# A change to a kernel

A Trainium2 kernel in raw Bass. Each change is traced through the code before it is run; then its result is given, and at the end why.

## The inputs

From the reference program:

~~~python
kernel_name = 'mk_gnn_resnorm_d2_gnn_r32_1cd0ec'
~~~

The reference program's inputs, by name, type and shape:

~~~text
x: float32 [3125, 128]
src: int32 [100000]
dst: int32 [100000]
edge_weight: float32 [100000]
L0_gnn_Ws: float32 [2, 128, 128]
L0_gnn_bs: float32 [2, 128]
L0_gnn_Wn: float32 [2, 128, 128]
L0_gnn_bn: float32 [2, 128]
L0_gnn_Wa: float32 [2, 256]
L0_gnn_ba: float32 [2]
L0_gnn_gamma: float32 [2, 128]
L0_gnn_beta: float32 [2, 128]
L1_gnn_kernel: float32 [128, 128]
L1_gnn_bias: float32 [128]
~~~

## The kernel

This version passes the check below. Parts that the changes do not touch are left out, as marked.

~~~python
from contextlib import ExitStack
import concourse.bass as bass
from concourse import mybir
ALU = mybir.AluOpType
ACT = mybir.ActivationFunctionType
AX = mybir.AxisListType
F32 = mybir.dt.float32
F16 = mybir.dt.float16
BF16 = mybir.dt.bfloat16
I32 = mybir.dt.int32
I16 = mybir.dt.int16
U8 = mybir.dt.uint8
EPS_NORM = 1e-5
EPS_SCORE = 1e-6
SCALE = float(1 << 15)
BOUND = (60000.0 + 4095.0 / 256) / SCALE
ROUND = float(3 << 22)
def gnn_kernel(nc, x, src, dst, edge_weight, Ws, bs, Wn, bn, Wa, ba, gamma, beta, kernel1, bias1, out):
    N, D = x.shape
    E = src.shape[0]
    L = Ws.shape[0]
    P = 125
    T = N // P
# ... lines 24 to 26 left out
    PER_BANK = 4
    BANKFULS = -(-T // PER_BANK)
    NW = D + 2
    ONE, B = D, D + 1
    WIN = 2
    GW = 25
    KEYS = WIN * T
    COLS = -(-N // (WIN * P))
    GROUPS = -(-N // (WIN * GW))
    SLOTS = 128
    HV = 128
# ... lines 38 to 41 left out
    SPLIT = [(0, 9), (9, 17), (17, 25)]
    CW = COLS * P * WIN
    GC = GW * WIN
    JT = 5
    JC = JT * P
    NJ = T // JT
    READY = [-(-(j + 1) * JC // GC) for j in range(NJ)]
    RING = 4
    def span(q):
        return range(q * PER_BANK, min(T, (q + 1) * PER_BANK))
    CHUNKS = L * NJ
    STEPS = [(c, r) for c in range(NJ) for r in range(T)]
    EARLY = 5 * PER_BANK
    STEPS += [(c, r) for rs in (range(EARLY), range(EARLY, T)) for c in (NJ, NJ + 1) for r in rs]
    STEPS += [(c, r) for c in range(NJ + 2, CHUNKS) for r in range(T)]
# ... lines 57 to 63 stand in the diff
        n = READY[j + 1] - READY[j]
        for k in range(n):
            COUNT_AT[READY[j] + k] = j * T + int((k + 0.5) * 22 / n)
    def pieces_of(q, l):
# ... lines 68 to 70 left out
    PIECES, NODE_AT, PIECE_BANK = [], [], []
# ... lines 72 to 79 left out
    for q, at in ((0, 46), (1, 71), (2, 96)):
        for k, kind in enumerate(pieces_of(q, 1)):
            place(at + 2 * k + (k > 0), (kind, q, 1), 7)
    for q, at in ((3, 119), (5, 146)):
        for k, kind in enumerate(pieces_of(q, 1)):
            for r in (q, q + 1):
                if kind in pieces_of(r, 1):
                    place(at + 2 * k + (k > 0) + r - q, (kind, r, 1), (7, 6, 5, 4)[(2 * k + r - q) % 4])
# ... lines 88 to 96 stand in the diff
    def by_scalar(piece):
        return piece[0] in ("turn", "logit", "last", "parts")
    PIECE_NO = {p: i for i, p in enumerate(PIECES)}
    def copied_count(piece):
        scalar = by_scalar(piece)
        return sum(by_scalar(p) == scalar for p in PIECES[:PIECE_NO[piece] + 1])
    V_PARTS = [(3, "den"), (4, "sums"), (9, "residual"), (10, "stats"), (11, "spread"), (17, "gamma"), (18, "beta")]
    V_OUTER = [(19, "again"), (20, "stats2"), (21, "spread2"), (24, "norm2")]
    S_PARTS = [(7, "gelu"), (15, "norm")]
    def parts_after(n, table, outer=()):
# ... lines 107 to 112 left out
    with ExitStack() as ctx:
        def sb(name, shape, dt=F32):
            return ctx.enter_context(nc.sbuf_tensor(name, shape, dt))
        def sem(name):
            return ctx.enter_context(nc.semaphore(name))
        ps = ctx.enter_context(nc.psum_tensor("ps", [128, 8, 512], F32))
        xs = sb("xs", [P, T, D])
        xa = sb("xa", [128, T * D])
        nb = sb("nb", [128, T * NW])
# ... lines 122 to 125 left out
        wpairs = sb("weight_pairs", [128, COLS * 5 * GW, 2, 2], F16)
        hot = sb("hot", [128, 2 * GW * (HV + KEYS)], F16)
# ... lines 128 to 151 left out
        hcur = sb("hcur", [P, 2, 2, D])
# ... lines 153 to 167 left out
        accT = xa[:, 0:N]
        accum = xa[0:P, 0:T * D].rearrange("p (t d) -> p t d", d=D)
        NB = [a[0:P, 0:T * NW].rearrange("p (t d) -> p t d", d=NW) for a in (nb, nb2)]
        KW = nb[:, 0:2 * KEYS * GW].bitcast(F16).rearrange("q (s w j k) -> q s w j k", s=2, w=GW, j=2)
# ... lines 172 to 178 stand in the diff
        flat = arena[:]
        class Carve:
            def __init__(self):
                self.at = 0
            def __call__(self, parts, n):
# ... lines 184 to 196 left out
        both_e = cut(P, K)
        parts_e = cut(P, K).bitcast(F16).rearrange("p (k j) -> p k j", j=2)
        above = cut(P, (COLS * P + 1) // 2).bitcast(F16)[:, 0:COLS * P]
        rise = cut(P, (T + 2) // 2).bitcast(F16)[:, 0:T + 1]
# ... lines 201 to 207 stand in the diff
        cut = Carve()
        src_i = cut(P, K).bitcast(I32)
        dst_i = cut(P, K).bitcast(I32)
# ... lines 211 to 286 left out
        A_hot = sem("C_onehots_ready")
        A_bank = sem("C_banks_ready")
        A_ev = sem("C_banks_copied")
        B_s = sem("scores_ready")
        B_p = sem("counted_scores_ready")
        B_mm = sem("attention_steps_done")
        B_ev = sem("sums_copied")
        pre_gelu = sem("pre_gelu_ready")
        gelu_ok = sem("gelu_ready")
        spread_ok = sem("deviations_ready")
        spread2_ok = sem("outer_deviations_ready")
        aggr_ok = sem("means_and_variances_ready")
        root_ok = sem("inverse_roots_ready")
        norm_ok = sem("rows_normalised")
        new_x = sem("features_ready")
        v_chain = sem("vector_chain_of_chunks")
# ... lines 303 to 309 stand in the diff
        C_ev = sem("W_banks_copied")
        C_t = sem("W_transposes_ready")
        C_tev = sem("W_transposes_copied")
        C_h = sem("h_rows_copied")
        C_o = sem("out_products_ready")
        C_add = sem("out_products_added")
# ... lines 316 to 337 left out
        tiles = "(t p) d -> p t d"
        ROWS = ((0, 112), (112, P))
# ... lines 340 to 343 left out
        PART_HALVES = ((0, 8), (8, COLS))
# ... lines 345 to 365 left out
        LAST_G = GROUPS - 5 * LAST
        FREE_A, FREE_AEV = 4, 3
        FREE_B = RING
        FREE_C, FREE_CEV, FREE_T, FREE_TEV, FREE_O, FREE_ADD = 4, 3, 14, 2, 7, 7
        BUILD_BANK = (4, 5, 6)
# ... lines 371 to 378 stand in the diff
                column(i * 2 + 4, 0, 5, 3)
            for s in range(3 + 2 * ((LAST - 3) // 2), LAST):
                column(s, s % 2, 5, 3)
            column(LAST, LAST % 2, LAST_G, 3)
        def behind_items(ks):
# ... lines 384 to 398 left out
        def products_in(ng, g):
            at, found = -1, []
            for kind, a, b in column_items(ng):
                if kind == "build":
                    at = a
# ... lines 404 to 411 left out
        def general_loads(sp, l):
            if l == 0:
                sp.wait_ge(A_ev, 3 * READY[0] + FREE_AEV)
                sp.dma_start(src_i, src.rearrange("(p k) -> p k", k=K)).then_inc(g_in, 16)
# ... lines 416 to 422 stand in the diff
                sp.dma_start(a_table.rearrange("(o n) d -> o (n d)", o=1), ab[0:1, 0:N]).then_inc(tab, 16)
            else:
                wait_units(sp, units_by(L))
                sp.dma_start(h_table.rearrange(tiles, p=P), so[:]).then_inc(tab, 16)
            sp.wait_ge(tab, 32 * (l + 1) if l < L else 32 * L + 16)
        @block.sync
        def _(sp):
            by_k = "(p k) -> p k"
            for r0, r1 in ROWS:
                sp.dma_start(dst_e[r0:r1], dst.rearrange(by_k, k=K)[r0:r1]).then_inc(dst_in, 16)
            for r0, r1 in ((0, 112), (112, P - 1)):
                sp.dma_start(prev_e[1 + r0:1 + r1], dst[0:E - K].rearrange(by_k, k=K)[r0:r1]).then_inc(dst_in, 16)
            for r0, r1 in ROWS:
                sp.dma_start(src_e[r0:r1], src.rearrange(by_k, k=K)[r0:r1]).then_inc(src_in, 16)
            sp.wait_ge(src_in, 32)
            for r0, r1 in ROWS:
                sp.dma_start(xs[r0:r1], x.rearrange(tiles, p=P)[r0:r1]).then_inc(xs_in, 16)
            for r0, r1 in ROWS:
                sp.dma_start(wgt_e[r0:r1], edge_weight.rearrange(by_k, k=K)[r0:r1]).then_inc(wgt_in, 16)
# ... lines 442 to 446 left out
                sp.dma_start(gam[:, l, :], gamma[l].partition_broadcast(P)).then_inc(w_in[1], 16)
                sp.dma_start(bet[:, l, :], beta[l].partition_broadcast(P)).then_inc(w_in[1], 16)
            sp.dma_start(kern[:], kernel1).then_inc(w_in[1], 16)
# ... lines 450 to 462 stand in the diff
            for q in range(BANKFULS):
                t = span(q)
                sp.wait_ge(fin_ok, q + 1)
                for r0, r1 in ROWS:
                    sp.dma_start(out.rearrange(tiles, p=P)[r0:r1, t.start:t.stop, :], so[r0:r1, t.start:t.stop, :]).then_inc(out_ok, 16)
            sp.wait_ge(out_ok, 32 * BANKFULS)
# ... lines 469 to 476 left out
        def _(pool):
# ... lines 478 to 482 left out
            nc.gpsimd.iota(iota16[:], pattern=[[1, HV]], base=0, channel_multiplier=0, allow_small_or_imprecise_dtypes=True).then_inc(reps, 1)
            nc.gpsimd.memset(minus_mid[:], -(KEYS - 1) / 2).then_inc(half_ok, 1)
            nc.gpsimd.memset(minus_half[:], -0.5).then_inc(half_ok, 1)
            nc.gpsimd.memset(limit[:], KEYS * KEYS / 4).then_inc(half_ok, 1)
            pool.wait_ge(z_out, 32)
            pool.wait_ge(bidx_ok, 1)
            for c in range(COLS):
                pool.indirect_dma_start(near_z[:, c, :] if c < NEAR else far_z[:, c - NEAR, :], None, z_words,
                                        bass.IndirectOffsetOnAxis(bidx[:, c:c + 1], 0)).then_inc(near_in if c < NEAR else far_in, 16)
            pool.wait_ge(w_out, 32)
            for c in range(COLS):
                pool.indirect_dma_start(parts_w[:, c, :], None, w_words,
                                        bass.IndirectOffsetOnAxis(bidx[:, c:c + 1], 0)).then_inc(parts_in, 16)
            pool.wait_ge(half_ok, 3)
            fast = is_fast(pool)
            with pool.If(fast == 1):
                k = 0
                for n in range(NSTEPS + 1):
                    parts = parts_after(n, V_PARTS, V_OUTER) if n < NSTEPS else [("spread", CHUNKS - 1), ("spread2", CHUNKS - 1)]
# ... lines 502 to 505 left out
                for q in range(BANKFULS):
                    spread(pool, k + q, q % 2, len(span(q))).then_inc(y_ok, 1)
            with pool.If(fast == 0):
                uses = 0
                for l in range(PASSES):
                    pool.wait_ge(tab, 32 * (l + 1) if l < L else 32 * L + 16)
                    with pool.Fori(0, K) as k:
                        pool.wait_ge(g_idx[l], k * 2 + 2)
                        pool.wait_ge(g_msg[l], k + 1)
                        pool.sem_inc(g_go[l], 1)
                        if l < L:
                            pool.indirect_dma_start(rows, None, node_table, bass.IndirectOffsetOnAxis(gidx, 0)).then_inc(g_rows[l], 16)
                            pool.indirect_dma_start(a_dst, None, a_table, bass.IndirectOffsetOnAxis(aidx, 0)).then_inc(g_rows[l], 16)
                        else:
                            pool.indirect_dma_start(rows[:, 0:D], None, h_table, bass.IndirectOffsetOnAxis(gidx, 0)).then_inc(g_rows[l], 16)
# ... lines 521 to 523 left out
                for q in range(BANKFULS):
                    spread(pool, uses + q, q % 2, len(span(q))).then_inc(y_ok, 1)
        def wait_copied(eng, piece):
            eng.wait_ge(pc_sa if by_scalar(piece) else pc_sv, copied_count(piece))
        def count_group(pe, G):
            slot = G % 2
            pe.wait_ge(A_hot, G + 1)
            for i, (w0, w1) in enumerate(SPLIT):
                pe.wait_ge(A_ev, G * 3 + (i + 1))
                for w in range(w0, w1):
                    last = pe.matmul(ps[:, 4 + i, (w - w0) * KEYS:(w - w0 + 1) * KEYS], HI[:, slot, w, :],
                                     KEY[:, slot, w, :], start=True, stop=True)
                last.then_inc(A_bank, 1)
        def attention_step(pe, n):
            c, r = STEPS[n]
            nbl = NB[c // NJ]
            if n == FIRST_STEP[c]:
# ... lines 541 to 552 stand in the diff
            for k in range(JT):
                last = pe.matmul(ps[0:P, SUM_BANK[c] + k // 3, (k % 3) * (D + 1):(k % 3 + 1) * (D + 1)],
                                 SC[n % RING][:, k * P:(k + 1) * P], nbl[:, r, 0:D + 1],
                                 start=(r == 0 and k % 3 == 0), stop=False, skip_group_check=True)
            last.then_inc(B_mm, 1)
        def unit(pe, i):
# ... lines 559 to 579 left out
            else:
                c0, c1 = l
# ... lines 582 to 588 left out
        def bank_free(pe, i):
            b = PIECE_BANK[i]
            before = [k for k in range(i) if PIECE_BANK[k] == b]
            if before:
                wait_copied(pe, PIECES[before[-1]])
            elif b in BUILD_BANK:
                pe.wait_ge(A_ev, 3 * GROUPS + FREE_AEV)
        def piece(pe, i):
# ... lines 597 to 599 left out
            if kind == "turn":
                pe.wait_ge(new_x, (l - 1) * NJ + t[-1] // JT + 1)
                for k in t:
                    last = pe.transpose(ps[:, b, (k - t[0]) * P:(k - t[0] + 1) * P], xs[:, k, :], ident[0:P, 0:P])
            elif l:
                wait_copied(pe, ("turn", q, l))
# ... lines 606 to 612 left out
            if kind == "parts":
                if q == 0:
                    pe.wait_ge(parts_in, 16 * COLS)
                c0, c1 = PART_HALVES[q % 2]
# ... lines 617 to 627 left out
            if kind == "self":
                for m, k in enumerate(t[2:]):
                    last = pe.matmul(ps[0:P, b, m * D:(m + 1) * D], xT[:, k * P:(k + 1) * P], wideS[:, l, :], start=True, stop=True)
            if kind == "last":
# ... lines 632 to 644 stand in the diff
                for i, at in enumerate(NODE_AT):
# ... lines 646 to 663 stand in the diff
                for r in span(q):
                    last = pe.transpose(ps[0:P, bank, (r % PER_BANK) * P:(r % PER_BANK + 1) * P],
                                        W[par][:, r, k * P:(k + 1) * P], ident[0:P, 0:P])
                last.then_inc(C_t, 1)
            def product(sp, par, q, ks, turned):
                pe.wait_ge(C_tev, turned)
                if q == 0:
                    pe.wait_ge(C_h, sp + 1)
                pe.wait_ge(C_add, sp * 7 + (FREE_ADD + (q - 2 if q >= 3 else (0, -2, -1)[q])))
                n = len(span(q)) * P
                for k in range(ks):
                    last = pe.matmul(ps[:, OUT_BANK[q % 3], 0:n], hcur[:, par, k, :],
                                     WT[k][:, q * PER_BANK:q * PER_BANK + len(span(q)), :].rearrange("p r c -> p (r c)"),
                                     start=(k == 0), stop=(k == ks - 1))
                last.then_inc(C_o, 1)
# ... lines 679 to 694 stand in the diff
            pe.wait_ge(pc_sa, copied_count(("last", BANKFULS - 1, 2)))
            columns_loop(pe, column)
            def back(q):
                pe.wait_ge(C_add, LAST * 7 + q + 1 + FREE_ADD)
                if q == 0:
                    pe.wait_ge(C_ev, LAST * 15 + 3 * LAST_G + FREE_CEV)
                elif q >= 3:
# ... lines 702 to 714 left out
        def general_products(pe, l):
# ... lines 716 to 724 left out
            pe.sem_inc(g_used[l], 1)
# ... lines 726 to 729 left out
        def _(pe):
# ... lines 731 to 764 left out
            pe.sem_inc(A_bank, FREE_A)
# ... lines 766 to 789 left out
        def turned(q):
            t = span(q)
            return xT[:, t.start * P:t.stop * P]
        def bank_of_turned(q):
            return ps[:, q % 4, 0:len(span(q)) * P]
        def count_copies(act, G):
# ... lines 796 to 803 stand in the diff
            if l and r % PER_BANK == 0:
                wait_copied(act, ("mixed", r // PER_BANK, 1))
            if l and r == 0:
                wait_copied(act, ("logit", ((j + 1) * JT - 1) // PER_BANK, 1))
            act.wait_ge(B_mm, n + 1)
            nc.scalar.activation(SC[n % RING], ab[:, j * JC:(j + 1) * JC], ACT.Sigmoid, bias=NB[l][:, r, B:B + 1]).then_inc(B_s, 1)
        def scalar_part(act, kind, c):
            l, j = c // NJ, c % NJ
            if kind == "gelu":
                act.wait_ge(pre_gelu, c + 1)
                u = accum[:, j * JT:(j + 1) * JT, :]
                nc.scalar.activation(u, u, ACT.Gelu).then_inc(gelu_ok, 1)
                return
            act.wait_ge(spread_ok, c + 1)
            for k in range(JT):
                t = j * JT + k
                last = nc.scalar.activation(xs[:, t, :], xs[:, t, :], ACT.Identity, bias=nmr[:, c % 2, k:k + 1], scale=rstd[:, c % 2, k:k + 1])
            last.then_inc(norm_ok, 1)
        def copy_unit(act, i):
# ... lines 823 to 827 left out
            if kind == "last":
                t = span(q)
                nc.scalar.copy(so[:, t.start:t.stop, :], ps[0:P, b, 0:len(t) * D].rearrange("p (t d) -> p t d", d=D)).then_inc(un_sa, 1)
            elif kind == "logit":
                n = len(span(q)) * P
                nc.scalar.activation(ab[:, q * PER_BANK * P:q * PER_BANK * P + n], ps[0:P, b, 0:n], ACT.Identity, bias=ba_b[:, l:l + 1]).then_inc(un_sa, 1)
# ... lines 834 to 840 left out
        def copy_piece(act, i):
# ... lines 842 to 844 left out
            if kind == "parts":
                copy_edges(b, 0, 2 + q // 2, *PART_HALVES[q % 2]).then_inc(pc_sa, 1)
            elif kind == "turn":
                nc.scalar.copy(xT[:, t[0] * P:t[0] * P + n], ps[:, b, 0:n]).then_inc(pc_sa, 1)
            elif kind == "logit":
                nc.scalar.activation(ab[:, t[0] * P:t[0] * P + n], ps[0:P, b, 0:n], ACT.Identity, bias=ba_b[:, l:l + 1]).then_inc(pc_sa, 1)
            else:
# ... lines 852 to 859 stand in the diff
                for kind, c in parts_after(n, S_PARTS):
                    scalar_part(act, kind, c)
                for i, at in enumerate(NODE_AT):
# ... lines 863 to 919 stand in the diff
        def output_rows(act):
            for q in range(BANKFULS):
                act.wait_ge(y_ok, q + 1)
                for k, t in enumerate(span(q)):
                    last = nc.scalar.activation(so[:, t, :], so[:, t, :], ACT.Identity, bias=nmr[:, q % 2, k:k + 1], scale=rstd[:, q % 2, k:k + 1])
                last.then_inc(fin_ok, 1)
        @block.scalar
        def _(act):
            act.dma_start(wideN[:, 0, 0:D], Wn[0]).then_inc(w_in[0], 16)
            act.dma_start(wa2[:, 0, :], Wa[0, D:2 * D].partition_broadcast(D)).then_inc(w_in[0], 16)
            act.dma_start(wa1[:, 0:1], Wa[0, 0:D].unsqueeze(1)).then_inc(w_in[0], 16)
            for r0, r1 in ROWS:
                act.dma_start(biasN[r0:r1, 0, 0:D], bn[0].partition_broadcast(r1 - r0)).then_inc(w_in[0], 16)
            act.dma_start(ba_b[:, 0:1], ba[0:1].partition_broadcast(P)).then_inc(w_in[0], 16)
            act.dma_start(wideS[:, 0, :], Ws[0]).then_inc(w_in[0], 16)
            for r0, r1 in ROWS:
                act.dma_start(biasS[r0:r1, 0, :], bs[0].partition_broadcast(r1 - r0)).then_inc(w_in[0], 16)
            by_rows = "(p b) w -> p (b w)"
            act.wait_ge(z_ok, 1)
            for r0, r1 in ROWS:
                act.dma_start(z_table.rearrange(by_rows, b=T)[r0:r1], both_e[r0:r1]).then_inc(z_out, 16)
            act.dma_start(wideN[:, 1, 0:D], Wn[1]).then_inc(wide1_in, 16)
            act.dma_start(wa2[:, 1, :], Wa[1, D:2 * D].partition_broadcast(D)).then_inc(wide1_in, 16)
            act.dma_start(wa1[:, 1:2], Wa[1, 0:D].unsqueeze(1)).then_inc(wide1_in, 16)
            for r0, r1 in ROWS:
                act.dma_start(biasN[r0:r1, 1, 0:D], bn[1].partition_broadcast(r1 - r0)).then_inc(wide1_in, 16)
            def features_copied(l):
                for q in range(1, BANKFULS, 2):
                    act.wait_ge(xt_ps, l * BANKFULS + q + 1)
                    nc.scalar.copy(turned(q), bank_of_turned(q)).then_inc(xt_sa, 1)
            features_copied(0)
            act.wait_ge(bound_ok, 1)
            nc.scalar.activation(parts_e[:, :, 0], bounded, ACT.Copy, scale=SCALE).then_inc(parts_ok, 1)
            act.wait_ge(rest_ok, 1)
            nc.scalar.copy(parts_e[:, :, 1], rest).then_inc(parts_ok, 1)
            act.wait_ge(parts_ok, 2)
            for r0, r1 in ROWS:
                act.dma_start(w_table.rearrange(by_rows, b=T)[r0:r1], parts_e.rearrange("p k j -> p (k j)").bitcast(F32)[r0:r1]).then_inc(w_out, 16)
# ... lines 958 to 996 left out
            with act.If(fast == 0):
                for l in range(PASSES):
# ... lines 999 to 1002 left out
                    if l < L:
# ... lines 1004 to 1006 left out
                        for j in range(NJ):
                            act.wait_ge(g_pre, l * NJ + j + 1)
# ... lines 1009 to 1011 left out
        def onehot_of(to, a, G, n):
            at = pairs[:, a, 2 * GW * G:2 * GW * (G + 1)] if isinstance(G, int) else pairs[:, a, bass.ds(G * (2 * GW), 2 * GW)]
            return nc.vector.tensor_tensor(to.rearrange("q w (v u) -> q w v u", u=2),
                                           at.rearrange("q (w u) -> q w u", u=2).unsqueeze(2).to_broadcast([128, GW, n // 2, 2]),
                                           iota16[:, 0:n].rearrange("q (v u) -> q v u", u=2).unsqueeze(1).to_broadcast([128, GW, n // 2, 2]),
                                           ALU.is_equal)
        def count_onehots(dve, G):
            dve.wait_ge(A_bank, G * 3 + 1)
            onehot_of(HI[:, G % 2], 0, G, HV)
            onehot_of(KEY[:, G % 2], 1, G, KEYS).then_inc(A_hot, 1)
        def product(dve, n):
            c, r = STEPS[n]
            j = c % NJ
# ... lines 1025 to 1031 stand in the diff
            marks[0] += 1
        def marked(dve):
            dve.wait_ge(v_chain, marks[0])
        def sums_of(c):
            parts = []
# ... lines 1037 to 1040 left out
        def vector_part(dve, kind, c):
            l, j = c // NJ, c % NJ
            t0 = j * JT
            y, u = xs[:, t0:t0 + JT, :], accum[:, t0:t0 + JT, :]
            if kind == "den":
                dve.wait_ge(B_mm, END[c] + FREE_B)
# ... lines 1047 to 1050 left out
            elif kind == "sums":
                marked(dve)
                if l == 0:
                    dve.wait_ge(pc_sv, copied_count(("self", (t0 + JT - 1) // PER_BANK, 0)))
                else:
                    dve.wait_ge(pc_sv, copied_count(("mixed" if j == NJ - 1 else "self", min((t0 + JT - 1) // PER_BANK, BANKFULS - 1), 1)))
                for sums, scores, t, n in sums_of(c):
                    for k in range(n):
                        last = nc.vector.scalar_tensor_tensor(accum[:, t + k, :], sums[:, k, :], den[:, t + k:t + k + 1], so[:, t + k, :],
                                                              ALU.mult, ALU.add)
                last.then_inc(pre_gelu, 1)
                dve.sem_inc(B_ev, 1)
            elif kind == "residual":
                dve.wait_ge(gelu_ok, c + 1)
                dve.wait_ge(xs_in, 32)
                mark(nc.vector.tensor_tensor(y, y, u, ALU.add))
            elif kind in ("stats", "stats2"):
                marked(dve)
                for k in range(JT):
# ... lines 1070 to 1076 left out
            elif kind == "norm2":
                dve.wait_ge(spread2_ok, c - NJ + 1)
                for k in range(JT):
                    last = nc.vector.tensor_scalar(y[:, k, :], y[:, k, :], mv[:, c % 2, k, 0:1], rstd[:, c % 2, k:k + 1], ALU.subtract, ALU.mult)
                last.then_inc(new_x, 1)
# ... lines 1082 to 1084 left out
            elif kind == "beta":
                marked(dve)
                last = nc.vector.tensor_tensor(y, y, bet[:, l, :].unsqueeze(1).to_broadcast([P, JT, D]), ALU.add)
                if l == 0:
                    last.then_inc(new_x, 1)
                else:
# ... lines 1091 to 1098 stand in the diff
            mark(last)
            marked(dve)
            nc.vector.tensor_scalar(veps[:, b, 0:n], mv[:, b, 0:n, 1], EPS_NORM, None, ALU.add)
            nc.vector.tensor_scalar(nmean[:, b, 0:n], mv[:, b, 0:n, 0], -1.0, None, ALU.mult).then_inc(aggr_ok, 1)
        def copy_products(dve, i):
# ... lines 1104 to 1116 left out
            elif kind == "mixed":
                wide(0, t[-1], 1)
                last = own(NW, t[0], min(2, len(t)))
# ... lines 1120 to 1131 stand in the diff
                    if at + 2 == n and not by_scalar(PIECES[i]):
                        copy_products(dve, i)
        def output_of(dve, q, sums, mark, marked):
            t, n = span(q), len(span(q))
# ... lines 1136 to 1142 left out
            if q >= 2:
                dve.wait_ge(fin_ok, q - 1)
            aggregate(dve, q % 2, n, mark, marked)
        def last_onehots(dve):
# ... lines 1147 to 1160 stand in the diff
                dve.wait_ge(C_o, sp * 7 + (q + 1 + FREE_O))
                dve.wait_ge(C_add, sp * 7 + (q + 1))
                nc.vector.tensor_tensor(part, part, ps[:, OUT_BANK[q % 3], 0:n], ALU.add).then_inc(C_add, 1)
            def column(s, par, ng, behind):
                for g in range(ng):
                    build(s * 5 + g, (par + g) % 2)
                    if g and behind > 1:
                        for q in products_in(ng, g - 1):
                            add(s - 1, q)
                    if g == 0 and behind > 2:
                        for q in products_in(5, 4):
                            add(s - 2, q)
# ... lines 1173 to 1202 left out
        def general_sums(dve, l):
# ... lines 1204 to 1233 left out
            with dve.Fori(0, K) as k:
                nc.vector.tensor_copy(gidx, g_i[:, bass.ds(k, 1)]).then_inc(g_idx[l], 1)
                nc.vector.tensor_copy(aidx, dst_i[:, bass.ds(k, 1)]).then_inc(g_idx[l], 1)
                dve.wait_ge(g_used[l], k + 1)
                nc.vector.tensor_scalar(oh_row, iota_f[0:P, 0:P], row[:, bass.ds(k, 1)], None, ALU.is_equal).then_inc(g_hot[l], 1)
                nc.vector.tensor_scalar(oh_blk, iota_f[0:P, 0:T], blk[:, bass.ds(k, 1)], None, ALU.is_equal).then_inc(g_hot[l], 1)
                dve.wait_ge(g_hot[l], k * 2 + 2)
                nc.vector.tensor_tensor(onehot, oh_row.unsqueeze(1).to_broadcast([P, T, P]), oh_blk.unsqueeze(2).to_broadcast([P, T, P]),
                                        ALU.mult).then_inc(g_oh[l], 1)
                if l < L:
                    dve.wait_ge(g_score[l], k + 1)
                    nc.vector.tensor_scalar(oh_s, oh_blk, score, None, ALU.mult)
                    nc.vector.tensor_scalar(msg, rows[:, 0:D], score, None, ALU.mult).then_inc(g_msg[l], 1)
                else:
                    dve.wait_ge(g_rows[l], k * 16 + 16)
                    nc.vector.tensor_scalar(msg, rows[:, 0:D], wgt[:, bass.ds(k, 1)], None, ALU.mult).then_inc(g_msg[l], 1)
            dve.wait_ge(g_used[l], K + 1)
            if l == L:
                for q in range(BANKFULS):
                    n = len(span(q))
                    sums = ps[0:P, q, 0:n * D].rearrange("p (t d) -> p t d", d=D)
# ... lines 1255 to 1262 left out
            for j in range(NJ):
                y, u = xs[:, j * JT:(j + 1) * JT, :], accum[:, j * JT:(j + 1) * JT, :]
                link(nc.vector.tensor_tensor(u, u, den[:, j * JT:(j + 1) * JT].unsqueeze(2).to_broadcast([P, JT, D]), ALU.mult))
                nc.vector.tensor_tensor(u, u, so[:, j * JT:(j + 1) * JT, :], ALU.add).then_inc(g_pre, 1)
                dve.wait_ge(g_gelu, l * NJ + j + 1)
                dve.wait_ge(xs_in, 32)
                link(nc.vector.tensor_tensor(y, y, u, ALU.add))
                link(normalise(j))
# ... lines 1271 to 1277 stand in the diff
        g_steps = [0]
        g_spreads = [0]
        @block.vector
        def _(dve):
# ... lines 1282 to 1299 left out
            nc.vector.scalar_tensor_tensor(both_e, dst_e, float(N), src_e, ALU.mult, ALU.add).then_inc(z_ok, 1)
# ... lines 1301 to 1306 left out
            dve.sem_inc(consts, 1)
# ... lines 1308 to 1313 left out
            nc.vector.tensor_scalar(bidx[:], bidx_f[:], float(LASTB), float(BLOCK), ALU.min, ALU.mult).then_inc(bidx_ok, 1)
# ... lines 1315 to 1326 left out
            def copy_units(units):
                for kind, q, l in units:
# ... lines 1329 to 1332 left out
                    if kind == "wide":
                        t0, n, m, to, bias = 3 * q, min(3, T - 3 * q), NW, NB[0], biasN
                    else:
                        t0, n, m, to, bias = q * PER_BANK, len(span(q)), D, so, biasS
# ... lines 1337 to 1400 left out
~~~

## The check

Each version is built for the chip and then run in the instruction-level simulator with its race detector on. The run must end, and the outputs must be finite and agree with the reference within bounds. A version can fail by a data race, a semaphore race, a deadlock, NaN or inf, wrong values, a read of memory that it has not written, or a refusal by the build. The simulator fills memory that was never written with NaN and refuses most reads of bytes that still belong to an earlier tile. The race detector takes semaphore waits and drains, with what follows from them, as order. Queue order serves between TensorE's matmuls and transposes, except in the row-tile case below; on another engine it does not order a compute instruction's write after an earlier compute instruction's read, whatever the distance. It also counts as data races, when nothing orders them, two engines on one PSUM bank and 32-partition quadrant, reads included; two matmuls from different row tiles of one tiling mode into one bank and quadrant; and two Pool instructions in which different Q7 cores both read or both write the same 16 partitions, the cores being counted from each operand's start partition. A wait on an engine's compute instruction covers its earlier compute instructions. Most reads of SBUF or PSUM bytes last written under another tensor's name are refused, padding included.

## Change 1, to the kernel above

~~~diff
--- before.py
+++ after.py
@@ -57,7 +57,7 @@
     NSTEPS = len(STEPS)
     FIRST_STEP = [min(n for n, s in enumerate(STEPS) if s[0] == c) for c in range(CHUNKS)]
     END = [max(n for n, s in enumerate(STEPS) if s[0] == c) + 1 for c in range(CHUNKS)]
-    SUM_BANK = [0, 2, 0, 2, 0, 2, 0, 4, 0, 2]
+    SUM_BANK = [0, 2, 0, 2, 0, 2, 0, 2, 0, 2]
     STEP_OF = {s: n for n, s in enumerate(STEPS)}
     COUNT_AT = {}
     for j in range(NJ - 1):
@@ -88,9 +88,13 @@
     for q, at in ((0, 196), (1, 202), (2, 226)):
         place(at, ("turn", q, 2), 7)
         place(at + 3, ("last", q, 2), 7)
-    ENDING = [("sums", CHUNKS - 1), ("build", 0), ("turn", 3, 2), ("residual", CHUNKS - 1), ("build", 1), ("last", 3, 2),
-              ("outer", CHUNKS - 1), ("build", 2), ("again", CHUNKS - 1), ("turn", 4, 2), ("last", 4, 2), ("build", 3), ("turn", 5, 2), ("last", 5, 2),
-              ("build", 4), ("turn", 6, 2), ("last", 6, 2)]
+    KEY_STEP = (128, 150, 186, 204, 224)
+    BUILD_STEP = (177, 179, 193, 211, 231)
+    ENDING = [("sums", CHUNKS - 1), ("column", 0), ("column", 1), ("gelu", CHUNKS - 1), ("product", 0), ("build", 5), ("column", 2), ("product", 1),
+              ("residual", CHUNKS - 1), ("turn", 3, 2), ("last", 3, 2), ("column", 3), ("product", 2), ("norm", CHUNKS - 1), ("build", 6),
+              ("column", 4), ("product", 3), ("outer", CHUNKS - 1), ("turn", 4, 2), ("last", 4, 2), ("column", 5), ("product", 4), ("build", 7),
+              ("again", CHUNKS - 1), ("column", 6), ("turn", 5, 2), ("last", 5, 2), ("product", 5), ("build", 8), ("turn", 6, 2), ("last", 6, 2),
+              ("product", 6), ("build", 9)]
     for item in ENDING:
         if item[0] in ("turn", "last"):
             place(NSTEPS, item, 7)
@@ -172,7 +176,6 @@
         HI = hot[:, 0:2 * GW * HV].rearrange("q (s w v) -> q s w v", s=2, v=HV)
         KEY = hot[:, 2 * GW * HV:].rearrange("q (s w v) -> q s w v", s=2, v=KEYS)
         x_in = hot[:].bitcast(F32)[0:P, 0:T * D].rearrange("p (t d) -> p t d", d=D)
-        x_tail = nb[0:P, 2 * KEYS * GW:2 * KEYS * GW + JC // P * D].rearrange("p (t d) -> p t d", d=D)
         ident16 = score_bufs[:, 0:64].bitcast(BF16)
         identh = nb2[:, 2 * COLS * SLOTS - NEAR * SLOTS:2 * COLS * SLOTS - NEAR * SLOTS + 64].bitcast(F16)
         SC = [score_bufs[:, j * JC:(j + 1) * JC] for j in range(RING)]
@@ -201,7 +204,17 @@
         halves = cut(P, 2 * T).rearrange("p (a b) -> p a b", a=2)
         near_q = cut(P, NEAR * SLOTS).rearrange("p (c e) -> p c e", c=NEAR)
         below = cut(P, COLS * T).rearrange("p (c b) -> p c b", b=T)
-        C = flat[0:P, 0:-(-T * CW // 4)].bitcast(U8)[:, 0:T * CW].rearrange("p (r c) -> p r c", r=T)
+        C_WORDS = -(-T * JC // 4)
+        C_WIDE = [JC] * (NJ - 1) + [GROUPS * GC - (NJ - 1) * JC]
+        counts = [flat[0:P, j * C_WORDS:j * C_WORDS + -(-T * w // 4)].bitcast(U8)[:, 0:T * w].rearrange("p (r c) -> p r c", r=T)
+                  for j, w in enumerate(C_WIDE)]
+        spare = (NJ - 1) * C_WORDS + -(-T * C_WIDE[-1] // 4)
+        assert spare + JT * D <= 20352
+        slot1 = GW * HV // 2
+        x_of = [hot[:].bitcast(F32)[0:P, slot1:slot1 + JT * D], hot[:].bitcast(F32)[0:P, slot1 + JT * D:slot1 + 2 * JT * D],
+                flat[0:P, spare:spare + JT * D], hot[:].bitcast(F32)[0:P, slot1:slot1 + JT * D],
+                nb[0:P, 2 * KEYS * GW:2 * KEYS * GW + JT * D]]
+        x_of = [v.rearrange("p (t d) -> p t d", d=D) for v in x_of]
         cut = Carve()
         W = [cut(P, T * 2 * P).rearrange("p (r c) -> p r c", r=T) for _ in range(2)]
         WT = [cut(P, T * P).rearrange("p (r q) -> p r q", r=T) for _ in range(2)]
@@ -303,7 +316,8 @@
         pc_ps = sem("pieces_ready")
         pc_sv = sem("pieces_copied_by_vector")
         pc_sa = sem("pieces_copied_by_scalar")
-        x0_in = sem("input_reloaded")
+        x0_in = [sem(f"input_reloaded{j}") for j in range(NJ)]
+        again_ok = sem("first_outer_residual_done")
         C_hot = sem("W_onehots_ready")
         C_key = sem("W_keys_ready")
         C_bank = sem("W_banks_ready")
@@ -371,8 +385,8 @@
         TURN_BANK = (0, 1)
         OUT_BANK = (7, 2, 3)
         BACK_BANK = (4, 5, 6)
+        FIRST_BANK = (2, 3)
         def columns_loop(eng, column):
-            column(1, 1, 5, 1)
             column(2, 0, 5, 2)
             with eng.Fori(0, (LAST - 3) // 2) as i:
                 column(i * 2 + 3, 1, 5, 3)
@@ -416,7 +430,7 @@
                 sp.dma_start(dst_i, dst.rearrange("(p k) -> p k", k=K)).then_inc(g_in, 16)
                 sp.dma_start(wgt, edge_weight.rearrange("(p k) -> p k", k=K)).then_inc(g_in, 16)
                 sp.dma_start(bias_rows, bias1.partition_broadcast(P)).then_inc(g_in, 16)
-                sp.dma_start(x_in, x.rearrange(tiles, p=P)).then_inc(x0_in, 16)
+                sp.dma_start(x_in, x.rearrange(tiles, p=P)).then_inc(x0_in[0], 16)
             if l < L:
                 wait_units(sp, units_by(l))
                 sp.dma_start(node_table.rearrange(tiles, p=P), NB[0]).then_inc(tab, 16)
@@ -450,13 +464,17 @@
             sp.dma_start(bi1[:], bias1.unsqueeze(1)).then_inc(w_in[1], 16)
             fast = is_fast(sp)
             with sp.If(fast == 1):
-                sp.wait_ge(A_bank, 3 * GROUPS + FREE_A)
-                early = T - JT
-                for r0, r1 in ROWS:
-                    sp.dma_start(x_in[r0:r1, 0:early, :], x.rearrange(tiles, p=P)[r0:r1, 0:early, :]).then_inc(x0_in, 16)
+                def reload(j):
+                    for r0, r1 in ROWS:
+                        sp.dma_start(x_of[j][r0:r1], x.rearrange(tiles, p=P)[r0:r1, j * JT:(j + 1) * JT, :]).then_inc(x0_in[j], 16)
+                reload(2)
                 sp.wait_ge(B_mm, END[NJ - 1] + FREE_B)
-                for r0, r1 in ROWS:
-                    sp.dma_start(x_tail[r0:r1], x.rearrange(tiles, p=P)[r0:r1, early:T, :]).then_inc(x0_in, 16)
+                reload(4)
+                sp.wait_ge(C_bank, 3 * 2 + FREE_C)
+                reload(0)
+                reload(1)
+                sp.wait_ge(again_ok, 1)
+                reload(3)
             with sp.If(fast == 0):
                 for l in range(PASSES):
                     general_loads(sp, l)
@@ -541,12 +559,6 @@
                 before = [b for b in range(c) if SUM_BANK[b] == SUM_BANK[c]]
                 if before:
                     pe.wait_ge(B_ev, before[-1] + 1)
-                if SUM_BANK[c] == 4:
-                    for i, p in enumerate(PIECES):
-                        if PIECE_BANK[i] in (4, 5):
-                            last_of = p
-                    pe.wait_ge(pc_sv, copied_count(("mixed", BANKFULS - 1, 1)))
-                    pe.wait_ge(pc_sa, copied_count(("logit", BANKFULS - 1, 1)))
             if c >= NJ and r % PER_BANK == 0:
                 wait_copied(pe, ("mixed", r // PER_BANK, 1))
             pe.wait_ge(B_p, n + 1)
@@ -632,13 +644,33 @@
                 for m, k in enumerate(t):
                     last = pe.matmul(ps[0:P, b, m * D:(m + 1) * D], xT[:, k * P:(k + 1) * P], kern[:], start=True, stop=True)
             last.then_inc(pc_ps, 1)
+        def early_slot(G):
+            return 1 if G == 1 else 0
+        def build(pe, G, slot, i):
+            w0, w1 = SPLIT[i]
+            pe.wait_ge(C_hot, G + 1)
+            pe.wait_ge(C_ev, G * 3 + (i + 1))
+            for w in range(w0, w1):
+                for j in range(2):
+                    last = pe.matmul(ps[:, BUILD_BANK[i], (w - w0) * KEYS:(w - w0 + 1) * KEYS], HI[:, slot, w, :],
+                                     KW[:, slot, w, j, :], start=(j == 0), stop=(j == 1))
+            last.then_inc(C_bank, 1)
         def attention_products(pe):
             pe.wait_ge(w_in[L - 1], LOADS[L - 1])
             pe.wait_ge(wide_ok, L)
             wait_units(pe, len(UNITS) - 1)
             pe.sem_inc(B_mm, FREE_B)
+            pe.sem_inc(C_bank, FREE_C)
             for n in range(NSTEPS):
                 attention_step(pe, n)
+                for G, at in enumerate(BUILD_STEP):
+                    if at == n:
+                        if G == 0:
+                            pe.wait_ge(A_ev, 3 * GROUPS + FREE_AEV)
+                            pe.wait_ge(pc_sv, copied_count(("mixed", BANKFULS - 1, 1)))
+                            pe.wait_ge(pc_sa, copied_count(("logit", BANKFULS - 1, 1)))
+                        for i in range(3):
+                            build(pe, G, early_slot(G), i)
                 for G, at in COUNT_AT.items():
                     if at == n:
                         count_group(pe, G)
@@ -646,18 +678,8 @@
                     if at == n:
                         piece(pe, i)
         def last_products(pe):
-            pe.sem_inc(C_bank, FREE_C)
             pe.sem_inc(C_t, FREE_T)
             pe.sem_inc(C_o, FREE_O)
-            def build(G, slot, i):
-                w0, w1 = SPLIT[i]
-                pe.wait_ge(C_hot, G + 1)
-                pe.wait_ge(C_ev, G * 3 + (i + 1))
-                for w in range(w0, w1):
-                    for j in range(2):
-                        last = pe.matmul(ps[:, BUILD_BANK[i], (w - w0) * KEYS:(w - w0 + 1) * KEYS], HI[:, slot, w, :],
-                                         KW[:, slot, w, j, :], start=(j == 0), stop=(j == 1))
-                last.then_inc(C_bank, 1)
             def turn(par, q, k, evacs, n, bank):
                 pe.wait_ge(C_ev, evacs)
                 pe.wait_ge(C_tev, n + 1)
@@ -679,16 +701,34 @@
             def column(s, par, ng, behind):
                 for kind, a, b in column_items(ng):
                     if kind == "build":
-                        build(s * 5 + a, (par + a) % 2, b)
+                        build(pe, s * 5 + a, (par + a) % 2, b)
                     elif kind == "turn":
                         turn(1 - par, a, b, s * 15 + FREE_CEV, (s - 1) * 14 + (2 * a + b), TURN_BANK[b])
                     else:
                         product(s - 1, 1 - par, a, 2, (s - 1) * 14 + (2 * a + 2 + FREE_TEV))
-            pe.wait_ge(B_ev, CHUNKS - 2)
+            def first_column_product(q):
+                pe.wait_ge(C_tev, 2 * q + 2 + FREE_TEV)
+                if q == 0:
+                    pe.wait_ge(C_h, 1)
+                    pe.wait_ge(B_ev, CHUNKS)
+                elif q >= 2:
+                    pe.wait_ge(C_add, FREE_ADD + q - 1)
+                n = len(span(q)) * P
+                for k in range(2):
+                    last = pe.matmul(ps[:, FIRST_BANK[q % 2], 0:n], hcur[:, 0, k, :],
+                                     WT[k][:, q * PER_BANK:q * PER_BANK + len(span(q)), :].rearrange("p r c -> p (r c)"),
+                                     start=(k == 0), stop=(k == 1))
+                last.then_inc(C_o, 1)
+            pe.wait_ge(B_ev, CHUNKS - 1)
             for item in ENDING:
                 if item[0] == "build":
                     for i in range(3):
-                        build(item[1], item[1] % 2, i)
+                        build(pe, item[1], item[1] % 2, i)
+                elif item[0] == "column":
+                    for k in range(2):
+                        turn(0, item[1], k, 15 + FREE_CEV, 2 * item[1] + k, TURN_BANK[k])
+                elif item[0] == "product":
+                    first_column_product(item[1])
                 elif item[0] in ("turn", "last"):
                     piece(pe, PIECE_NO[item])
             pe.wait_ge(B_ev, CHUNKS)
@@ -796,8 +836,21 @@
             for i, (w0, w1) in enumerate(SPLIT):
                 act.wait_ge(A_bank, G * 3 + (i + 1 + FREE_A))
                 n = (w1 - w0) * WIN
-                nc.scalar.copy(C[:, :, G * GC + WIN * w0:G * GC + WIN * w0 + n],
-                               ps[0:P, 4 + i, 0:n * T].rearrange("p (c r) -> p r c", r=T)).then_inc(A_ev, 1)
+                sums = ps[0:P, 4 + i, 0:n * T].rearrange("p (c r) -> p r c", r=T)
+                c0 = G * GC + WIN * w0
+                j = min(c0 // JC, NJ - 1)
+                here = n if j == NJ - 1 else min(n, (j + 1) * JC - c0)
+                last = nc.scalar.copy(counts[j][:, :, c0 - j * JC:c0 - j * JC + here], sums[:, :, 0:here])
+                if here < n:
+                    last = nc.scalar.copy(counts[j + 1][:, :, 0:n - here], sums[:, :, here:n])
+                last.then_inc(A_ev, 1)
+        def build_copy(act, G, g, par, i):
+            w0, w1 = SPLIT[i]
+            act.wait_ge(C_bank, G * 3 + (i + 1 + FREE_C))
+            n = (w1 - w0) * WIN
+            c0 = g * GC + WIN * w0
+            nc.scalar.activation(W[par][:, :, c0:c0 + n], ps[0:P, BUILD_BANK[i], 0:n * T].rearrange("p (c r) -> p r c", r=T), ACT.Copy,
+                                 scale=1.0 / SCALE).then_inc(C_ev, 1)
         def attention_score(act, n):
             c, r = STEPS[n]
             l, j = c // NJ, c % NJ
@@ -852,8 +905,14 @@
                 nc.scalar.copy(so[:, t[0]:t[-1] + 1, :], ps[0:P, b, 0:len(t) * D].rearrange("p (t d) -> p t d", d=D)).then_inc(pc_sa, 1)
         def attention_scores(act):
             wait_units(act, len(UNITS) - 1)
+            act.sem_inc(C_ev, FREE_CEV)
             for n in range(NSTEPS):
                 attention_score(act, n)
+                for G, at in enumerate(BUILD_STEP):
+                    if at + 3 == n:
+                        act.wait_ge(B_p, max(END[NJ], END[NJ + 1]))
+                        for i in range(3):
+                            build_copy(act, G, G, 0, i)
                 for G, at in COUNT_AT.items():
                     if at + 3 == n:
                         count_copies(act, G)
@@ -863,57 +922,49 @@
                     if at + 3 == n and by_scalar(PIECES[i]):
                         copy_piece(act, i)
         def last_copies(act):
-            act.sem_inc(C_ev, FREE_CEV)
             act.sem_inc(C_tev, FREE_TEV)
-            def build(G, g, par, i):
-                w0, w1 = SPLIT[i]
-                act.wait_ge(C_bank, G * 3 + (i + 1 + FREE_C))
-                n = (w1 - w0) * WIN
-                c0 = g * GC + WIN * w0
-                nc.scalar.activation(W[par][:, :, c0:c0 + n], ps[0:P, BUILD_BANK[i], 0:n * T].rearrange("p (c r) -> p r c", r=T), ACT.Copy,
-                                     scale=1.0 / SCALE).then_inc(C_ev, 1)
             def turn(sp, q, k, n, bank):
                 act.wait_ge(C_t, n + (1 + FREE_T))
                 act.wait_ge(C_o, sp * 7 + (q + 1))
                 m = len(span(q))
                 nc.scalar.copy(WT[k][:, q * PER_BANK:q * PER_BANK + m, :],
                                ps[0:P, bank, 0:m * P].rearrange("p (r c) -> p r c", c=P)).then_inc(C_tev, 1)
-            def rows_of_h(s, par, ks, behind):
-                if behind > 1:
+            def rows_of_h(s, par, ks):
+                if not isinstance(s, int) or s > 1:
                     act.wait_ge(C_o, s * 7)
-                else:
-                    act.wait_ge(pc_sa, copied_count(("last", BANKFULS - 1 if behind else 0, 2)))
                 h = so[:, bass.ds(s * 2, ks), :] if not isinstance(s, int) else so[:, 2 * s:2 * s + ks, :]
                 nc.scalar.copy(hcur[:, par, 0:ks, :], h).then_inc(C_h, 1)
             def first_product(q):
                 n = len(span(q)) * P
                 act.wait_ge(C_o, q + 1 + FREE_O)
-                nc.scalar.activation(accT[:, q * PER_BANK * P:q * PER_BANK * P + n], ps[:, OUT_BANK[q % 3], 0:n], ACT.Identity,
+                nc.scalar.activation(accT[:, q * PER_BANK * P:q * PER_BANK * P + n], ps[:, FIRST_BANK[q % 2], 0:n], ACT.Identity,
                                      bias=bi1[:]).then_inc(C_add, 1)
             def column(s, par, ng, behind):
-                rows_of_h(s, par, 2 if ng == 5 else 1, behind)
+                rows_of_h(s, par, 2 if ng == 5 else 1)
                 act.wait_ge(C_t, s * 14)
                 for kind, a, b in column_items(ng):
                     if kind == "build":
-                        build(s * 5 + a, a, par, b)
+                        build_copy(act, s * 5 + a, a, par, b)
                     elif kind == "turn":
                         turn(s - 1, a, b, (s - 1) * 14 + (2 * a + b), TURN_BANK[b])
-                    elif behind == 1 and a:
-                        first_product(a - 1)
-                if behind == 1:
-                    first_product(BANKFULS - 1)
             act.wait_ge(B_p, NSTEPS)
-            rows_of_h(0, 0, 2, 0)
+            act.wait_ge(pc_sa, copied_count(("last", 0, 2)))
+            rows_of_h(0, 0, 2)
+            rows_of_h(1, 1, 2)
             for item in ENDING:
                 if item[0] == "build":
                     for i in range(3):
-                        build(item[1], item[1], 0, i)
+                        build_copy(act, item[1], item[1] - 5, 1, i)
+                elif item[0] == "column":
+                    for k in range(2):
+                        turn(0, item[1], k, 2 * item[1] + k, TURN_BANK[k])
+                elif item[0] == "product":
+                    first_product(item[1])
                 elif item[0] in ("turn", "last"):
                     copy_piece(act, PIECE_NO[item])
-                elif item[0] == "sums":
-                    scalar_part(act, "gelu", item[1])
-                elif item[0] == "residual":
-                    scalar_part(act, "norm", item[1])
+                elif item[0] in ("gelu", "norm"):
+                    scalar_part(act, item[0], item[1])
+            act.wait_ge(pc_sa, copied_count(("last", BANKFULS - 1, 2)))
             columns_loop(act, column)
             for q in range(BANKFULS):
                 turn(LAST, q, 0, LAST * 14 + q, TURN_BANK[q % 2])
@@ -1025,7 +1076,7 @@
             if c < NJ and r == 0:
                 dve.wait_ge(A_ev, 3 * READY[j] + FREE_AEV)
             dve.wait_ge(B_s, n + 1)
-            nc.vector.tensor_tensor(SC[n % RING], SC[n % RING], C[:, r, j * JC:(j + 1) * JC], ALU.mult).then_inc(B_p, 1)
+            nc.vector.tensor_tensor(SC[n % RING], SC[n % RING], counts[j][:, r, 0:JC], ALU.mult).then_inc(B_p, 1)
         marks = [0]
         def mark(ins):
             ins.then_inc(v_chain, 1)
@@ -1091,8 +1142,10 @@
                     mark(last)
             elif kind == "again":
                 marked(dve)
-                dve.wait_ge(x0_in, 64)
-                mark(nc.vector.tensor_tensor(y, y, x_tail if j == NJ - 1 else x_in[:, t0:t0 + JT, :], ALU.add))
+                dve.wait_ge(x0_in[j], 32)
+                mark(nc.vector.tensor_tensor(y, y, x_of[j], ALU.add))
+                if j == 0:
+                    dve.sem_inc(again_ok, 1)
         def aggregate(dve, b, n, mark, marked):
             for k in range(n):
                 last = nc.vector.bn_aggr(mv[:, b, k, :], stats[:, k, :])
@@ -1120,12 +1173,36 @@
             else:
                 last = own(0, t[2], len(t) - 2)
             last.then_inc(pc_sv, 1)
+        def build_keys(dve, G, slot):
+            onehot_of(KEY[:, slot], 1, G, KEYS).then_inc(C_key, 1)
+        def weighted_keys(dve, G, slot):
+            dve.wait_ge(C_key, G + 1)
+            at = wpairs[:, G * GW:(G + 1) * GW] if isinstance(G, int) else wpairs[:, bass.ds(G * GW, GW)]
+            nc.vector.tensor_tensor(KW[:, slot].rearrange("q w j (v u) -> q w j v u", u=2),
+                                    KEY[:, slot].rearrange("q w (v u) -> q w v u", u=2).unsqueeze(2).to_broadcast([128, GW, 2, KEYS // 2, 2]),
+                                    at.unsqueeze(3).to_broadcast([128, GW, 2, KEYS // 2, 2]),
+                                    ALU.mult).then_inc(C_hot, 1)
+        def early_build(dve, n):
+            for G, at in enumerate(KEY_STEP):
+                if at == n:
+                    if G == 0:
+                        dve.wait_ge(A_bank, 3 * GROUPS + FREE_A)
+                        dve.wait_ge(B_mm, END[NJ - 1] + FREE_B)
+                        dve.wait_ge(pc_sa, copied_count(("parts", 3, 0)))
+                    elif G >= 2:
+                        dve.wait_ge(C_bank, (1 if G == 2 else G) * 3 + FREE_C)
+                    build_keys(dve, G, early_slot(G))
+                if at + 2 == n:
+                    onehot_of(HI[:, early_slot(G)], 0, G, HV)
+                if at + 4 == n:
+                    weighted_keys(dve, G, early_slot(G))
         def attention_weights(dve):
             for n in range(NSTEPS):
                 for G, at in COUNT_AT.items():
                     if max(at - 1, 0) == n:
                         count_onehots(dve, G)
                 product(dve, n)
+                early_build(dve, n)
                 for kind, c in parts_after(n, V_PARTS, V_OUTER):
                     vector_part(dve, kind, c)
                 for i, at in enumerate(NODE_AT):
@@ -1147,14 +1224,9 @@
             dve.sem_inc(C_add, FREE_ADD)
             def build(G, slot):
                 dve.wait_ge(C_bank, G * 3 + 1)
-                onehot_of(KEY[:, slot], 1, G, KEYS).then_inc(C_key, 1)
+                build_keys(dve, G, slot)
                 onehot_of(HI[:, slot], 0, G, HV)
-                dve.wait_ge(C_key, G + 1)
-                at = wpairs[:, G * GW:(G + 1) * GW] if isinstance(G, int) else wpairs[:, bass.ds(G * GW, GW)]
-                nc.vector.tensor_tensor(KW[:, slot].rearrange("q w j (v u) -> q w j v u", u=2),
-                                        KEY[:, slot].rearrange("q w (v u) -> q w v u", u=2).unsqueeze(2).to_broadcast([128, GW, 2, KEYS // 2, 2]),
-                                        at.unsqueeze(3).to_broadcast([128, GW, 2, KEYS // 2, 2]),
-                                        ALU.mult).then_inc(C_hot, 1)
+                weighted_keys(dve, G, slot)
             def add(sp, q):
                 n = len(span(q)) * P
                 part = accT[:, q * PER_BANK * P:q * PER_BANK * P + n]
@@ -1271,7 +1343,7 @@
                 link(nc.vector.tensor_tensor(y, y, gam[:, l, :].unsqueeze(1).to_broadcast([P, JT, D]), ALU.mult))
                 link(nc.vector.tensor_tensor(y, y, bet[:, l, :].unsqueeze(1).to_broadcast([P, JT, D]), ALU.add))
                 if l == L - 1:
-                    dve.wait_ge(x0_in, 16)
+                    dve.wait_ge(x0_in[0], 16)
                     link(nc.vector.tensor_tensor(y, y, x_in[:, j * JT:(j + 1) * JT, :], ALU.add))
                     link(normalise(j))
                 dve.sem_inc(g_x, 1)
~~~

### Trace

1. Hunks in order.
- SUM_BANK[7] goes from 4 to 2.
- KEY_STEP, BUILD_STEP and a new ENDING.
- x_tail is dropped. C is split into counts[0..4]. x_of[0..4] are views of hot, arena and nb.
- x0_in becomes five semaphores, and again_ok is added.
- FIRST_BANK is added, and column(1) leaves columns_loop.
- SP reloads each chunk separately.
- PE: the waits at bank 4 move to build 0, `build` is hoisted, early builds run inside the steps, and ENDING gains columns and first products.
- ACT: split count copies, early build copies, a new ENDING, and both hcur rows at its start.
- DVE: product reads counts[j], "again" reads x_of[j], early_build is added, and last_onehots reuses helpers.

2. Sizes. CHUNKS=10 with L=2 gives NJ=5, T=25, N=3125, KEYS=50, GROUPS=63, COLS=13. D=128 fits: ENDING's piece tiles and JT*D=640. Steps: c0–4 take 0–124; c5 takes 125–144 and 165–169; c6 takes 145–164 and 170–174; c7 ends at 200, c8 at 225, c9 at 250.

3. Arena. C_WORDS=ceil(15625/4)=3907. Bases are 0, 3907, 7814, 11721, 15628. C_WIDE[4]=3150-2500=650, so 4063 words end at 19691. x_of[2] is 19691..20331, within the asserted 20352. The old C already reached word 20313. W[0] is 0..6250, W[1] 6250..12500, WT 12500..18750. None reaches x_of[2].

4. Split count copies. G=12, i=1: c0=618, n=16, here=7; 7 columns go to counts[0] from 618 and 9 to counts[1] from 0. G=62, i=2: c0=3134, j=4, offset 634+16=650. Each column is written once. The increment sits on the later copy, which covers the earlier one. The DVE wait `3 * READY[j] + FREE_AEV` stands.

5. Does the early W[0] overwrite live counts? W[0] covers counts[0] and part of counts[1]. Their last readers are c5 and c6, ending at product 174. ACT has `act.wait_ge(B_p, max(END[NJ], END[NJ + 1]))` = 175. W[1] and WT are written only after `act.wait_ge(B_p, NSTEPS)`. That closes it.

6. SUM_BANK. c7 on banks 2,3 waits B_ev>=6, from sums(5) at DVE n=174. PE starts c7 at 175, so it stalls but needs nothing past itself: den(5) asks B_mm for step 169. c8 asks B_ev>=7 (n=179) and c9 asks B_ev>=8 (n=204). No cycle.

7. Early one-hots. G=0 at n=128 waits for all counting matmuls (last COUNT_AT is 96), for PE step 124, and for parts 3. KW is nb words 0..2500, and NB[0]'s last readers are the steps below 125, ordered by B_mm. Where parts 3 is placed is left out, so its step cannot be checked. Slots are 0,1,0,0,0. G=2 waits C_bank>=7 (group 0 done); G=3 waits 13 (groups 0–2); G=4 waits 16 (groups 0–3). The previous user of slot 0 is covered each time. KEY's DVE reader is ordered as well, since PE waited on its C_hot.

8. Could these stall for ever? Group 0 is issued after step 177, group 1 after 179. Group 1 waits C_ev>=4, from ACT n=180, whose score needs B_mm>=181, meaning PE step 176. DVE n=186 needs group 0; n=204 needs group 2, issued at 193 with C_hot 3 from n=190; n=224 needs group 3, issued at 211 with C_hot 4 from n=208. Group 4 is at 231, with C_hot 5 from 228. All are behind their waiters.

9. Build banks 4,5,6 against layer-1 pieces. Group 0 waits the last mixed and logit. Could a "self" piece evacuated later escape? Step 177 has waited B_p>=178. That product is later on DVE than the copies of pieces that start near 146, and a wait on an engine's compute instruction covers its earlier compute instructions.

10. x_of in hot. HI slot 1 is words 1600..3200; x_of[0]/[3] take 1600..2240 and x_of[1] takes 2240..2880. The reloads wait `C_bank, 3 * 2 + FREE_C` = 10, so group 1's matmuls are complete. Groups 2–4 use slot 0, and KEY starts at 3200. again(5) is at 189, again(6) at 194, again(8) at 244. Each waits 32 on its own semaphore, which is the full count of two DMAs. Build 5 rewrites slot 1 after again(8), whose mark was waited by stats2.

11. x_of[3] reuses x_of[0], ordered by `dve.sem_inc(again_ok, 1)`, which is not attached to the add. The Trainium skill's PSUM page warns that a sequencer increment can precede completion on silicon. The check, though, states that a wait on an engine's compute instruction covers its earlier compute instructions. In time, the add of 640 elements is short beside a DMA's roughly 2 µs fixed cost. Under this check it orders.

12. x_of[4] is nb 2500..3140, past KW, reloaded after PE finishes layer 0. x_of[2] is reloaded with no wait but is_fast. Early carve buffers reaching past word 19691 would overlap it. The visible cuts (K-sized, 813, 13, 50, 325, NEAR*128) sit far lower, but part of the list is left out.

13. Ending, PSUM. Columns use banks 0,1 after B_ev>=9 (c8 read). Products use 2,3 after B_ev>=10. For q>=2, `FREE_ADD + q - 1` means products 0..q-2 are copied, which frees bank q%2. Later product(1,1) on bank 2 asks only C_add>=12, while first product 6 used bank 2. Product(1,0) ahead of it asks 14, so all seven are copied. Bank 7 is covered by the kept pc_sa wait.

14. Ending, counts. Turn n waits C_tev>=n+1 against FREE_TEV=2: turns to n-2 are copied. evacs=18 covers groups 0–4. rows_of_h(0) and (1) read so rows 0–3, which are last piece 0. rows_of_h(2) waits C_o>=14, so hcur[0] is free. Column 2 on ACT waits C_t>=28, so W[0] is free. DVE add(1,q) waits C_add>=8+q, i.e. first product q.

15. accT shares xa with accum. Does a first product overwrite residual(9)'s input, columns 2560..3200? Only q=5 (2500..3000) and q=6 touch it. ACT reaches product 5 after copying turn 5, whose PE wait new_x>=10 follows norm2(9), hence residual(9). Products 0–4 stop at 2500, and older residuals precede B_p>=250.

16. Ending order. ACT and PE walk the same list. DVE sums(9) frees gelu, then product 0. Norm(9) needs residual(9), which precedes build 6 on DVE. Build 7 needs group 5, issued earlier by PE. The DVE loop over ENDING is left out; the old list also held kinds it had to skip.

17. The general path uses x0_in[0] with 16 on both sides.

18. Weighing. No printed line yields a fault. The riskiest new access is the reload of x_of[3] over x_of[0], closed by again_ok under the check's rule. Behind it stands reload(2), with no wait but is_fast. The forecast is a pass.

Verdict before the run: it passes the check (chance of passing: 79 in 100).

### Result

The version failed with a data race.

~~~text
RaceCondition: Single-core race (core 0)
WRITE(hot) without proper synchronization with prior op READ(hot) which is DVE instruction #581, but this WRITE is only synchronized with DVE instructions through #579. The current op is SDMA packets on HWDGE queue of SP (qSPDynamicHW) engines 0,1,2,3,4,5,6,7,8,9,10,11,12,13,14,15 (#27 on engine 0).
Prior Instruction I-10632 : DVE TensorTensor wait:S[input_reloaded0]>=32 out=[dt.float32@xs_set:[[3200, 125], [1, 640]]] in=[dt.float32@xs_set:[[3200, 125], [1, 640]], dt.float32@hot_set+1600:[[4450, 125], [1, 640]]] op=AluOpType.add  update:S[vector_chain_of_chunks]++1
Current Instruction I-96 :  SP DMACopy wait:S[first_outer_residual_done]>=1 out=[dt.float32@hot_set+1600:[[4450, 112], [128, 5], [1, 128]]] in=[dt.float32@in_x_dram_set+240000:[[128, 112], [16000, 5], [1, 128]]] queue=qSPDynamicHW mode=Copy oob_is_err=True cce_op=AluOpType.bypass single_packet=False ant_dge_precooked=True  update:S[input_reloaded3]+=16
~~~

## Trying a fix

Step 11 found this spot and wrongly let it pass: `dve.sem_inc(again_ok, 1)` is not carried by the add, DVE #581, so SP's wait orders the reload of `x_of[3]` only through #579. An earlier wait on `v_chain` must cover the add. The same slip is in `first_column_product`: `B_ev` comes from a bare `sem_inc`, while `pre_gelu` rides on the last read.

~~~diff
--- before.py
+++ after.py
@@ -711,5 +711,5 @@
                 if q == 0:
                     pe.wait_ge(C_h, 1)
-                    pe.wait_ge(B_ev, CHUNKS)
+                    pe.wait_ge(pre_gelu, CHUNKS)
                 elif q >= 2:
                     pe.wait_ge(C_add, FREE_ADD + q - 1)
@@ -1146,4 +1146,5 @@
                 mark(nc.vector.tensor_tensor(y, y, x_of[j], ALU.add))
                 if j == 0:
+                    marked(dve)
                     dve.sem_inc(again_ok, 1)
         def aggregate(dve, b, n, mark, marked):
~~~

`marked(dve)` waits for the add's own increment of `v_chain`, so `again_ok` and the reload follow the read. `stats2` makes the same wait anyway, so no cycle appears. On PE, `pre_gelu` reaches 10 on the last instruction of sums(9), ahead of the first product into banks 2 and 3; its ten increments match `CHUNKS`. What remains is a further fault in the long new ending, where several lines are left out. Chance of passing: 80 in 100.

The patched version passed the check.

The run confirms that the patched version passes; it was not run on a chip. The patch cures the fault on the first outer add: `marked(dve)` now puts its completion before `again_ok`. Its price is that the Vector engine waits for that add before the next product, where before it waited only at `stats2`, one step later. The change is otherwise kept. The swap of `B_ev` for `pre_gelu` was not tested alone, so that second race is argued from the code.

## Why change 1 failed

The deciding rule is in the Trainium skill's PSUM page: the sequencer waits for earlier instructions to be dispatched, not completed, so a trailing increment is no completion signal. Before the change no reload reused words of an earlier one, so no such order was needed.

A chip is exposed too (not run). By the skill's formula, a 640-element fp32 add lasts (640+151)/0.96, about 824 ns, while HWDGE's first byte takes about 600 ns, so the reload could overwrite words not yet read.

The trace in hindsight. Step 11 reached the exact line and cited the right warning, then closed it with "a wait on an engine's compute instruction covers its earlier compute instructions". It assumed that a detached `sem_inc` counts as such an instruction; it is sequencer work. The time argument was also wrong: it set the add against the DMA's fixed cost of roughly 2 µs, which is mostly completion latency, not against its first byte. Comparing `last.then_inc(new_x, 1)` with the detached increment would have shown the difference. Step 18 carried the same error into the forecast when it called the reload of `x_of[3]` closed by `again_ok` and found no fault in a printed line.

Step 13 trusted the same form: "Products use 2,3 after B_ev>=10". Product 0 otherwise waits only on `C_tev`, `C_h` and older work, and ACT does columns 0 and 1 before "gelu", so those waits do not cover the last read of chunk 9's sums. That is a likely second race, which no run showed; the patched version waits on `pre_gelu` there. At chunk starts, `pe.wait_ge(B_p, n + 1)` on a later DVE product protects the old form.

To carry over. When a change guards the reuse of a buffer or bank with a semaphore, check that the increment is attached by `then_inc` to the last reader or to a later compute instruction of that engine, that the engine has waited for the reader's completion or drained first, or that another wait ahead of the overwrite covers the reader, as `B_p` does at chunk starts; on its own, a bare `sem_inc` behind the reader does not prove that the read has finished.
